# A change to a kernel

A Trainium2 kernel in raw Bass. Each change is traced through the code before it is run; then its result is given, and at the end why.

## The inputs

From the reference program:

~~~python
kernel_name = 'mk_sandwich_d2_jaxref_r8_48b1c0'
~~~

The reference program's inputs, by name, type and shape:

~~~text
L0_attn_x: float32 [2, 1024, 128]
L0_attn_mem: float32 [64, 128]
L0_attn_wq: float32 [128, 128]
L0_attn_wk: float32 [128, 128]
L0_attn_wv: float32 [128, 128]
L0_attn_wo: float32 [128, 128]
L0_attn_w1: float32 [512, 128]
L0_attn_b1: float32 [512]
L0_attn_w2: float32 [128, 512]
L0_attn_b2: float32 [128]
L0_attn_lin1: float32 [128, 128]
L0_attn_lin2: float32 [128, 128]
L0_attn_alpha: float32 []
L0_attn_theta: float32 []
L0_ffn_router_w: float32 [8, 128]
L0_ffn_Wg: float32 [8, 352, 128]
L0_ffn_Wu: float32 [8, 352, 128]
L0_ffn_Wd: float32 [8, 128, 352]
L1_attn_Wd_q_w: float32 [128, 64]
L1_attn_Wd_q_b: float32 [64]
L1_attn_Wu_q_w: float32 [64, 128]
L1_attn_Wu_q_b: float32 [128]
L1_attn_Wq_r_w: float32 [64, 128]
L1_attn_Wq_r_b: float32 [128]
L1_attn_Wk_r_w: float32 [128, 128]
L1_attn_Wk_r_b: float32 [128]
L1_attn_Wd_kv_w: float32 [128, 64]
L1_attn_Wd_kv_b: float32 [64]
L1_attn_Wu_k_w: float32 [64, 128]
L1_attn_Wu_k_b: float32 [128]
L1_attn_Wu_v_w: float32 [64, 128]
L1_attn_Wu_v_b: float32 [128]
L1_attn_Wo_w: float32 [128, 128]
L1_attn_Wo_b: float32 [128]
L1_ffn_W_r: float32 [128, 128]
L1_ffn_W_k: float32 [128, 128]
L1_ffn_W_v: float32 [128, 128]
L1_ffn_mu_r: float32 [128]
L1_ffn_mu_k: float32 [128]
~~~

## The kernel

This version passes the check below. Parts that the changes do not touch are left out, as marked.

~~~python
from contextlib import ExitStack
import numpy as np
import concourse.bass as bass
from concourse import mybir
F32 = mybir.dt.float32
BF16 = mybir.dt.bfloat16
U32 = mybir.dt.uint32
ALU = mybir.AluOpType
ACT = mybir.ActivationFunctionType
AX = mybir.AxisListType
P = 128
B, S, D = 2, 1024, 128
# ... lines 13 to 16 left out
TOK = B * S
TT = TOK // P
# ... lines 19 to 21 left out
KW = P + WIN
PADC = P * (T0 + 1)
E, TOPK, I = 8, 2, 352
# ... lines 25 to 30 stand in the diff
          ("w1T", HID), ("w2", HID), ("w2T", HID)]
PACK_B = [("lin1T", D), ("lin2T", D), ("routerT", E), ("expert_no", E),
          ("WgT", E * I), ("WuT", E * I), ("WdT", E * I // P * D)]
PACK_C = [("Wdown", D), ("Wuq", D), ("Wqr", D), ("Wqr_sw", D), ("Wuk", D), ("Wkr", D), ("Wkr_sw", D), ("Wuv", D),
# ... lines 35 to 43 left out
class Count:
    def __init__(self, sem):
        self.sem, self.n = sem, 0
    def add(self, ins):
        self.n += 1
        ins.then_inc(self.sem, 1)
        return self.n
def build(nc, packA, packB, packC, x_in, mem, out):
# ... lines 52 to 55 left out
    with ctx:
        def sb(name, shape, dt=F32, c=ctx):
            return c.enter_context(nc.sbuf_tensor(name, shape, dt))
        def sem(name):
            return ctx.enter_context(nc.semaphore(name))
# ... lines 61 to 63 left out
        def w(name):
            for off, t in held:
                if name in off:
                    a, n = off[name]
                    return t[:, a:a + n]
        ident = w("ident")
        idb = sb("idb", [P, P], BF16)
        X = sb("X", [P, TT, D])
        Y = sb("Y", [P, TT, D])
        stats, mv = sb("y_stats", [P, TT, 6]), sb("y_mv", [P, TT, 2])
        epsc = sb("epsc", [P, 1])
        ps = ctx.enter_context(nc.psum_tensor("ps", [P, 8, NB], F32))
        loaded_a, loaded_b, loaded_c, loaded_x = sem("loaded_a"), sem("loaded_b"), sem("loaded_c"), sem("loaded_x")
        y_summed, y_stats_done = sem("y_summed"), sem("y_stats_done")
        norm_sems = {n: sem("rn_" + n) for n in NORM_SEMS}
        def y_statistics(k):
            return RowStatistics(stats, mv, y_summed, y_stats_done, TT * k)
        first_layer(nc, sem, w, ident, idb, ps, X, Y, y_statistics(0), epsc, WA, WB, packA, packB, x_in, mem,
                    loaded_a, loaded_b, loaded_x)
# ... lines 83 to 95 stand in the diff
    for t in range(tiles):
        dve.wait_ge(chain.sem, last - tiles + 1 + t)
        n = chain.add(dve.bn_aggr(mv[:, t, :], stats[:, t, :]))
    return n
class RowStatistics:
    def __init__(self, stats, mv, summed, done, base):
        self.stats, self.mv, self.summed, self.done, self.base = stats, mv, summed, done, base
# ... lines 103 to 106 left out
    def results(self, dve, j):
        for t in range(4 * j, 4 * j + 4):
            dve.wait_ge(self.summed, self.base + t + 1)
            dve.bn_aggr(self.mv[:, t, :], self.stats[:, t, :]).then_inc(self.done, 1)
    def block(self, dve, src, j):
        self.sums(dve, src, j)
        self.results(dve, j)
    def wait_all(self, dve):
# ... lines 115 to 225 stand in the diff
    with ExitStack() as c0:
        def sb(name, shape, dt=F32):
            return c0.enter_context(nc.sbuf_tensor(name, shape, dt))
# ... lines 229 to 233 left out
        with ExitStack() as c:
            def sbi(name, shape, dt=F32):
                return c.enter_context(nc.sbuf_tensor(name, shape, dt))
            XR = sbi("XR", [P, T0, D])
            XN = sbi("XN", [P, T0, D])
# ... lines 239 to 243 left out
            stats, mv = sbi("stats", [P, T0, 6]), sbi("mv", [P, T0, 2])
            std, rstd = sbi("std", [P, T0, 1]), sbi("rstd", [P, T0, 1])
# ... lines 246 to 249 left out
            mem_in, dve_done, var_ready, std_ready = (sem("mem_in"), sem("l0_dve_done"), sem("l0_var_ready"),
                                                      sem("l0_std_ready"))
            x_padded = sem("x_padded")
            xn_ready, turned, xt_ready = sem("l0_xn_ready"), sem("l0_turned"), sem("l0_xt_ready")
# ... lines 254 to 261 left out
                def _(sp):
                    sp.dma_start(XR[NPM:P, 0, :], x_in[0:NPM, :]).then_inc(loaded_x, 16)
                    sp.dma_start(XR[:, 1:8, :], x_in[NPM:NPM + 7 * P, :].rearrange("(t p) d -> p t d", p=P)).then_inc(loaded_x, 16)
                    sp.dma_start(XR[0:NPM, 8, :], x_in[S - NPM:S, :]).then_inc(loaded_x, 16)
                    sp.dma_start(XR[:, 9:T0, :], x_in[S:TOK, :].rearrange("(t p) d -> p t d", p=P)).then_inc(loaded_x, 16)
                    for t, a, b in OWN:
                        sp.dma_start(XR[a:b, t, :], mem).then_inc(loaded_x, 16)
                        sp.dma_start(XN[a:b, t, :], mem).then_inc(mem_in, 16)
                    sp.dma_start(X[:, :, :], x_in.rearrange("(t p) d -> p t d", p=P)).then_inc(x_in_ready, 16)
                    sp.dma_start(WB[:, :], packB).then_inc(loaded_b, 16)
# ... lines 272 to 284 left out
                    def then(ins):
                        pool.wait_ge(cast, casts.add(ins))
# ... lines 287 to 380 left out
                    def turn(j):
                        if j >= 2:
                            pe.wait_ge(xt_ready, j - 1)
                        for t in range(4 * j, min(4 * j + 4, T0)):
                            pe.wait_ge(xn_ready, t + 1)
                            ins = pe.transpose(ps[:, j % 2, P * (t % 4):P * (t % 4 + 1)], XN[:, t, :], ident)
                        ins.then_inc(turned, 1)
# ... lines 388 to 423 left out
            SB = (0, 1)
# ... lines 425 to 595 left out
                def _(pool):
                    for g in range(T0):
                        if g:
                            pool.wait_ge(q["sums_done"], 2 * g)
                        pool.wait_ge(q["err_ready"], g + 1)
                        pool.tensor_tensor(errsum[:, :], errsum[:, :], err[:, :], ALU.add).then_inc(q["sums_done"], 1)
                        pool.wait_ge(q["dz_ready"], g + 1)
                        pool.tensor_tensor(dzsum[:, :], dzsum[:, :], dz[:, :], ALU.add).then_inc(q["sums_done"], 1)
        updated_mlp(nc, sem, w, ident, ps, XT, OT, dzsum, errsum, G1, G2, Y, y_stat, loaded_b)
def updated_mlp(nc, sem, w, ident, ps, XT, OT, dzsum, errsum, G1, G2, Y, y_stat, loaded_b):
    with ExitStack() as c:
        def sb(name, shape, dt=F32):
            return c.enter_context(nc.sbuf_tensor("um_" + name, shape, dt))
# ... lines 609 to 617 left out
        dve_done, bsum_ready, g2t_ready, g2s_ready, new_ready = (sem("um_dve_done"), sem("um_bsum_ready"),
                                                                 sem("um_g2t_ready"), sem("um_g2s_ready"), sem("um_new_ready"))
        z_ready, h_ready, swa_psum, swa_ready, mem_psum, mem_ready = (sem("um_z_ready"), sem("um_h_ready"), sem("um_swa_psum"),
                                                                      sem("um_swa_ready"), sem("um_mem_psum"), sem("um_mem_ready"))
        g_psum, tanh_ready, mg_ready, turned, y_ready = (sem("um_g_psum"), sem("um_tanh_ready"), sem("um_mg_ready"),
                                                         sem("um_turned"), sem("um_y_ready"))
        a_done = sem("um_a_done")
        NJ = TOK // NB
        cols = [SM * (j // 2) + NPM + NB * (j % 2) for j in range(NJ)]
        with nc.Block() as block:
# ... lines 628 to 722 left out
            def _(act):
                def y_of(j):
                    act.wait_ge(turned, j + 1)
                    act.activation(Y[:, 4 * j:4 * j + 4, :], ps[:, 6, :].rearrange("p (t d) -> p t d", d=D), ACT.Copy,
                                   scale=0.5).then_inc(y_ready, 1)
                act.wait_ge(new_ready, 4)
                for j in range(NJ):
# ... lines 730 to 742 left out
                    act.activation(t1[:, :], ps[:, 6, :], ACT.Tanh, scale=0.5).then_inc(tanh_ready, 1)
                    act.wait_ge(g_psum, 2 * j + 2)
                    act.activation(t2[:, :], ps[:, 7, :], ACT.Tanh, scale=0.5).then_inc(tanh_ready, 1)
                y_of(NJ - 1)
                act.wait_ge(y_ready, NJ)
def wait(eng, sem, value):
# ... lines 749 to 801 stand in the diff
        comb = nc.dram_tensor("comb", [NJ, E, 4, P], F32, kind="Internal").ap()
        sg, cw, h = sb("sg", [P, 2, NB]), sb("cw", [P, 2, NB]), sb("h", [P, 2, NB])
        yT = sb("yT", [P, NB])
        ct_psum, ct_out, comb_out, cb_ready, gu_ready, silu_ready, cw_ready, mixed, h_ready, down_done, yt_out, turned, y_out = (
            sem("ex_" + n) for n in ("ct_psum ct_out comb_out cb_ready gu_ready silu_ready cw_ready mixed h_ready down_done yt_out "
                                     "turned y_out").split())
        GB, UB, YB, TB = 0, 2, 6, 7
# ... lines 809 to 821 left out
            return NC * i + (ch - 4 if ch >= 4 else ch - 2 if ch < 2 else ch - 4) + 1
# ... lines 823 to 829 stand in the diff
                    wait(pe, silu_ready, n - 1)
# ... lines 831 to 839 left out
                def turn(i):
                    wait(pe, yt_out, i + 1)
                    if isinstance(i, int) and i == 0:
                        pe.wait_ge(ct_out, 1)
                    wait(pe, y_out, i)
                    for n in range(4):
                        ins = pe.transpose(ps[:, TB, P * n:P * (n + 1)], yT[:, P * n:P * (n + 1)], ident)
                    ins.then_inc(turned, 1)
# ... lines 848 to 853 stand in the diff
                            down(i - 1, NC + ch - 2)
                        if ch == 3 and not first:
                            turn(i - 1)
# ... lines 857 to 861 left out
                    down(NJ - 1, ch)
# ... lines 863 to 868 stand in the diff
                    wait(act, down_done, NC * (i + 1))
                    wait(act, turned, i)
                    act.activation(yT[:, :], ps[:, YB, :], ACT.Copy).then_inc(yt_out, 1)
                def y_of(i):
                    wait(act, turned, i + 1)
# ... lines 874 to 888 left out
                sum_out(NJ - 1)
# ... lines 890 to 895 stand in the diff
                        e, _ = owners(ch)
                        wait(pool, silu_ready, n + 1)
                        wait(pool, cb_ready, 16 * (E * i + e + 1))
                        wait(pool, h_ready, n - 1)
                        pool.tensor_tensor(cw[:, ch % 2, :], sg[:, ch % 2, :], CB[:, e, :], ALU.mult).then_inc(cw_ready, 1)
                body(0)
                with pool.Fori(1, NJ) as i:
# ... lines 903 to 908 stand in the diff
                        _, rest = owners(ch)
                        wait(dve, cw_ready, n + 1)
                        if rest:
                            e, a, b = rest
                            wait(dve, silu_ready, n + 1)
                            wait(dve, cb_ready, 16 * (E * i + e + 1))
# ... lines 915 to 930 left out
                y_stat.block(dve, Y, NJ - 1)
# ... lines 932 to 937 stand in the diff
                sp.wait_ge(comb_out, 16 * NJ)
                def body(i):
                    for e in range(E):
                        wait(sp, cb_ready, 16 * (E * i + e))
                        wait(sp, h_ready, NC * (i - 1) + last_chunk(e) + 1)
                        src = comb[bass.ds(i, 1), e, :, :].rearrange("o t p -> (o t p)")
                        sp.dma_start(CB[:, e, :], src.partition_broadcast(P)).then_inc(cb_ready, 16)
# ... lines 945 to 951 stand in the diff
    NR, MR = 9 * DH1, 96
    KR = MR + 3
    NQ = 3
    with ExitStack() as c0:
        def sb(name, shape, dt=F32):
            return c0.enter_context(nc.sbuf_tensor("sa_" + name, shape, dt))
        VA = sb("VA", [P, NG, KC, 4, DH1 + 1])
        ATT = sb("ATT", [P, B, KC, 4, 4 * DH1])
# ... lines 960 to 965 stand in the diff
        stacked, st_ready, zeroed = sem("sa_stacked"), sem("sm_st_ready"), sem("sm_zeroed")
        NSTACK = 2 * 3
        IT = 4 * KC + 4
        def stack_rows(pool, n):
            for k, (dst, a, b, value) in enumerate(((QS, 64, MR, 0.0), (KS, 64, MR, 0.0), (KS, MR, KR, 1.0))):
                pool.wait_ge(rows_set, 1 + 3 * n + k)
                pool.memset(dst[a:b, n, :, :], value).then_inc(rows_set, 1)
        def stack(sp, g):
            wait(sp, stacked, 16 * NSTACK * g)
            if not (isinstance(g, int) and g < NQ):
                sp.wait_ge(st_ready, 2 * (IT * (g - NQ + 1) + 3))
            for i in range(3):
                rows = slice(3 * DH1 * i, 3 * DH1 * (i + 1))
                q_i = parts_q[i, bass.ds(DH1 * g, DH1), :].unsqueeze(0).to_broadcast([3, DH1, 4 * S])
                for dst, src in ((QS, q_i), (KS, parts_k[:, bass.ds(DH1 * g, DH1), :])):
                    sp.dma_start(dst[rows, bass.ds(g % NQ, 1), :, :].rearrange("r o h n -> r (o h n)"), src).then_inc(stacked, 16)
# ... lines 982 to 991 stand in the diff
                sem("sp_" + n) for n in "qk_ready first_part rest_ready second_part split".split())
            NJ = TOK // NB
# ... lines 994 to 999 stand in the diff
                    pool.memset(VG[:, :, :, :], 0.0).then_inc(zeroed, 1)
                    pool.memset(MS[:, :, :, :], 0.0).then_inc(zeroed, 1)
                    pool.wait_ge(zeroed, 2)
                @block.tensor
                def _(pe):
                    def down(j):
# ... lines 1006 to 1012 stand in the diff
# ... lines 1013 to 1027 left out
                def _(act):
                    def compressed(j):
# ... lines 1030 to 1036 stand in the diff
                        for k in range(2):
# ... lines 1038 to 1040 left out
                            act.activation(SPL[:, j % 2, k, 0, :], qk[:, u % 2, :], ACT.Copy).then_inc(first_part, 1)
                            act.wait_ge(rest_ready, u + 1)
                            act.activation(SPL[:, j % 2, k, 1, :], rest[:, u % 2, :], ACT.Copy).then_inc(second_part, 1)
                @block.vector
                def _(dve):
                    chain = Count(dve_done)
                    def third_part(u):
# ... lines 1048 to 1053 stand in the diff
                        cos, sin = w("cos")[:, pos], w("sin")[:, pos]
                        for k, (bank, psum, read, bs) in enumerate((((1, 2, 3), q_psum, q_read, ("b_uq", "b_qr", "b_qr_sw")),
# ... lines 1056 to 1076 left out
                        for n in range(4):
                            ins = dve.tensor_tensor(VA[:, 4 * b:4 * b + 4, kc + n, :, 0:DH1],
# ... lines 1079 to 1087 left out
                def _(sp):
                    for j in range(NJ):
                        b, pos = j // 2, slice(NB * (j % 2), NB * (j % 2 + 1))
                        for k, parts in enumerate((parts_q, parts_k)):
                            sp.wait_ge(split, 2 * j + k + 1)
                            dst = parts[:, D // 4 * b:D // 4 * (b + 1), :].rearrange("i r (h n) -> (r h) i n", h=4)
                            sp.dma_start(dst[:, :, pos], SPL[:, j % 2, k, :, :]).then_inc(parts_out[j % 2], 16)
                        if j == 1:
                            sp.wait_ge(parts_out[0], 16 * 2)
                            sp.wait_ge(parts_out[1], 16 * 2)
# ... lines 1098 to 1104 stand in the diff
        (st_used, pv_done, s_ready, smax_done, ms_ready, vg_ready, ou_ready, turned, small_done,
         rd_ready) = (sem("sm_" + n) for n in
                              "st_used pv_done s_ready smax_done ms_ready vg_ready ou_ready turned small_done rd_ready".split())
# ... lines 1108 to 1139 left out
        with nc.Block() as block:
            @block.sync
            def _(sp):
                for k in range(2):
                    sp.wait_ge(parts_out[k], 16 * TOK // NB)
                for g in range(1, NQ):
                    sp.wait_ge(rows_set, 1 + 3 * (g + 1))
                    stack(sp, g)
                with sp.Fori(NQ, NG) as g:
                    stack(sp, g)
            @block.gpsimd
            def _(pool):
                def values(g):
                    wait(pool, pv_done, SLOTS * g)
                    pool.tensor_copy(VG[:, :, :, 0:DH1 + 1],
                                     VA[:, bass.ds(g, 1), :, :, :].rearrange("p o k h d -> p (o k) h d")).then_inc(vg_ready, 1)
                values(0)
                pool.wait_ge(vg_ready, 1)
                for n in range(1, NQ):
                    stack_rows(pool, n)
                pool.wait_ge(rows_set, 1 + 3 * NQ)
                with pool.Fori(1, NG) as g:
                    values(g)
# ... lines 1163 to 1202 left out
                def turn(g, n):
                    wait(pe, ou_ready, 2 * g + n + 1)
                    for qt in range(4):
                        ins = pe.transpose(ps[:, PV + n, P * qt:P * (qt + 1)], OU[:, NB * n + P * qt:NB * n + P * (qt + 1)], ident)
                    ins.then_inc(turned, 1)
# ... lines 1208 to 1238 left out
            def _(act):
# ... lines 1240 to 1247 left out
                def body(g, first, last):
                    s = 0
                    for k, (kind, kc, h) in enumerate(items(last)):
# ... lines 1251 to 1254 left out
                        for n in range(2):
                            act.wait_ge(st_ready, at + n)
                            wait(act, pv_done, SLOTS * g + 4 * (kc - 2) + 2 * (n + 1))
                            act.activation(PR[:, kc % 2, h, NB * n:NB * (n + 1)], ps[:, ST + n, :], ACT.Exp,
                                           scale=SCALE).then_inc(st_used, 1)
# ... lines 1260 to 1271 left out
            def _(dve):
# ... lines 1273 to 1278 left out
                def split_maxima(g, h):
                    par, base = h % 2, 4 * (4 * g + h)
# ... lines 1281 to 1316 left out
                body(NG - 1, False, True)
# ... lines 1318 to 1324 stand in the diff
            def _(pe):
                for j in range(TT // 4):
# ... lines 1327 to 1337 left out
            def _(act):
                for j in range(TT // 4):
                    act.wait_ge(t_ready, j + 1)
                    wait(act, o_ready, j - 1)
                    act.activation(attT[:, j % 2, :, :], ps[:, j % 2, :].rearrange("p (t d) -> p t d", d=P), ACT.Copy).then_inc(t_out, 1)
            @block.vector
            def _(dve):
                for j in range(TT // 4):
                    dve.wait_ge(o_ready, j + 1)
                    dve.tensor_tensor(Y[:, 4 * j:4 * j + 4, :], ps[:, 2 + j % 2, :].rearrange("p (t d) -> p t d", d=D),
                                      w("b_o_row").unsqueeze(1).to_broadcast([P, 4, D]), ALU.add).then_inc(y_ready, 1)
# ... lines 1349 to 1359 stand in the diff
        r, kr, ka, o = sb("r", [P, 2, NB]), sb("kr", [P, 2, NB]), sb("ka", [P, 2, NB]), sb("o", [P, 2, NB])
        one_minus, shifted, zero, mixed = sem("cm_one_minus"), sem("cm_shifted"), sem("cm_zero"), sem("cm_mixed")
        rk_ready, r_out, k_out, ka_ready, v_ready, o_ready, turned, y_ready = (
            sem("cm_" + n) for n in "rk_ready r_out k_out ka_ready v_ready o_ready turned y_ready".split())
        with nc.Block() as block:
            @block.vector
            def _(dve):
                dve.tensor_scalar(om[:, 0:1], w("mu_r"), -1.0, 1.0, ALU.mult, ALU.add).then_inc(one_minus, 1)
                dve.tensor_scalar(om[:, 1:2], w("mu_k"), -1.0, 1.0, ALU.mult, ALU.add).then_inc(one_minus, 1)
                dve.wait_ge(zero, 4)
                def mix(j):
                    cols = slice(NB * j, NB * (j + 1))
                    for n, (mu, p, x) in enumerate((("mu_r", pr, xr), ("mu_k", pk, xk))):
# ... lines 1373 to 1378 stand in the diff
                    dve.wait_ge(k_out, j + 1)
                    wait(dve, v_ready, j - 1)
                    dve.tensor_tensor(ka[:, j % 2, :], kr[:, j % 2, :], kr[:, j % 2, :], ALU.mult).then_inc(ka_ready, 1)
# ... lines 1382 to 1385 left out
                    wait(dve, turned, j - 1)
                    dve.tensor_tensor(o[:, j % 2, :], r[:, j % 2, :], ps[:, 4 + j % 2, :], ALU.mult).then_inc(o_ready, 1)
                    if j >= 2:
                        dve.wait_ge(y_ready, j - 1)
                        y_stat.block(dve, Y, j - 2)
# ... lines 1391 to 1402 stand in the diff
                    pe.wait_ge(mixed, 2 * (j + 1))
                    wait(pe, r_out, j - 1)
# ... lines 1405 to 1410 stand in the diff
                    wait(pe, y_ready, j - 1)
                    for n in range(4):
                        ins = pe.transpose(ps[:, 6 + j % 2, P * n:P * (n + 1)], o[:, j % 2, P * n:P * (n + 1)], ident)
                    ins.then_inc(turned, 1)
                for j in range(NJ):
# ... lines 1416 to 1420 left out
                    if j:
                        turn(j - 1)
                turn(NJ - 1)
            @block.scalar
# ... lines 1425 to 1430 stand in the diff
                def y_of(j):
                    act.wait_ge(turned, j + 1)
# ... lines 1433 to 1440 stand in the diff
                    act.activation(kr[:, j % 2, :], ps[:, 2 + j % 2, :], ACT.Relu).then_inc(k_out, 1)
                    wait(act, o_ready, j - 1)
                    act.activation(r[:, j % 2, :], ps[:, j % 2, :], ACT.Sigmoid).then_inc(r_out, 1)
                    if j + 2 < NJ:
                        shift(j + 2)
# ... lines 1446 to 1452 stand in the diff
        a = np.asarray(parts[name])
# ... lines 1454 to 1457 left out
def _layout(x):
    def col(v):
        return np.asarray(v).reshape(-1, 1)
    def rows(v, n=P):
# ... lines 1462 to 1495 left out
    cc = {
# ... lines 1497 to 1527 left out
~~~

## The check

Each version is built for the chip and then run in the instruction-level simulator with its race detector on. The run must end, and the outputs must be finite and agree with the reference within bounds. A version can fail by a data race, a semaphore race, a deadlock, NaN or inf, wrong values, a read of memory that it has not written, or a refusal by the build. The simulator fills memory that was never written with NaN and refuses most reads of bytes that still belong to an earlier tile.

## Change 1, to the kernel above

~~~diff
--- before.py
+++ after.py
@@ -25,6 +25,7 @@
 NH1, DH1 = 16, 8
 DC = 64
 NB = 512
+NJT = TOK // NB
 EPS = 1e-5
 PACK_A = [("woT", D), ("wqT", D), ("wkT", D), ("wvT", D), ("ident", P), ("headmask", NH0), ("b1row", HID),
           ("b2row", D), ("alpha", 1), ("theta", 1), ("b1col", HC), ("b2col", 1), ("ones", 1), ("masks", 3 * KW), ("ones3", P),
@@ -83,13 +84,11 @@
         WC = sb("WC", [P, nC])
         held.append((offC, WC))
         XNT = sb("XNT", [P, TOK])
-        residual_norm(nc, norm_sems, ident, ps, X, Y, mv, XNT, epsc, 0)
-        experts(nc, sem, w, ident, ps, XNT, Y, y_statistics(1), loaded_b, WC, packC, loaded_c)
-        residual_norm(nc, norm_sems, ident, ps, X, Y, mv, XNT, epsc, 1)
-        second_attention(nc, sem, w, ident, idb, ps, XNT, Y, y_statistics(2), loaded_c)
-        residual_norm(nc, norm_sems, ident, ps, X, Y, mv, XNT, epsc, 2)
-        channel_mix(nc, sem, w, ident, ps, XNT, Y, y_statistics(3))
-        residual_norm(nc, norm_sems, ident, ps, X, Y, mv, None, epsc, 3, out)
+        def norm(number, c, banks, out=None):
+            return ResidualNorm(nc, c, norm_sems, ident, ps, X, Y, y_statistics(number), XNT, epsc, number, banks, out)
+        experts(nc, sem, w, ident, ps, XNT, Y, norm, y_statistics(1), loaded_b, WC, packC, loaded_c)
+        second_attention(nc, sem, w, ident, idb, ps, XNT, Y, norm, y_statistics(2), loaded_c)
+        channel_mix(nc, sem, w, ident, ps, XNT, Y, norm, y_statistics(3), out)
 def norm_statistics(dve, chain, src, tiles, stats, mv):
     for t in range(tiles):
         last = chain.add(dve.bn_stats(stats[:, t, :], src[:, t, :]))
@@ -115,111 +114,123 @@
         dve.wait_ge(self.done, self.base + TT)
 NORM_SEMS = {"std_ready": TT // 4, "factors": TT // 2, "std2_ready": TT // 4, "factors2": TT // 2, "xp_ready": TT, "x_summed": TT, "x_stats": TT,
              "x_ready": TT // 4, "xn_ready": TT - 4, "xn_last": 4, "turned": TT // 4, "evac": TT // 4, "stored": 0}
-def residual_norm(nc, sems, ident, ps, X, Y, mv, XNT, epsc, number, out=None):
-    NJ = TT // 4
-    with ExitStack() as c:
+class ResidualNorm:
+    def __init__(self, nc, c, sems, ident, ps, X, Y, y_stat, XNT, epsc, number, banks, out=None):
         def sb(name, shape, dt=F32):
             return c.enter_context(nc.sbuf_tensor("r%d_" % number + name, shape, dt))
-        std, rstd, shift = sb("std", [P, TT, 1]), sb("rstd", [P, TT, 1]), sb("shift", [P, TT, 1])
-        stats2, mv2 = sb("stats2", [P, TT, 6]), sb("mv2", [P, TT, 2])
-        std2, rstd2, shift2 = sb("std2", [P, TT, 1]), sb("rstd2", [P, TT, 1]), sb("shift2", [P, TT, 1])
-        XP = sb("XP", [P, TT, D])
-        XN = sb("XN", [P, TT, D])
-        def at_least(eng, name, value):
-            eng.wait_ge(sems[name], NORM_SEMS[name] * number + value)
-        block = c.enter_context(nc.Block())
-        four = [slice(4 * j, 4 * j + 4) for j in range(NJ)]
-        @block.vector
-        def _(dve):
-            own = RowStatistics(stats2, mv2, sems["x_summed"], sems["x_stats"], TT * number)
-            def factors(j, src, std, rstd, shift, deviation, ready):
-                at_least(dve, deviation, j + 1)
-                dve.reciprocal(rstd[:, four[j], :], std[:, four[j], :]).then_inc(sems[ready], 1)
-                at_least(dve, ready, 2 * j + 1)
-                dve.scalar_tensor_tensor(out=shift[:, four[j], :], in0=src[:, four[j], 0:1], scalar=-1.0, in1=rstd[:, four[j], :],
-                                         op0=ALU.mult, op1=ALU.mult).then_inc(sems[ready], 1)
-            def factors_y(j):
-                factors(j, mv, std, rstd, shift, "std_ready", "factors")
-            def sum_x(j):
-                for t in range(4 * j, 4 * j + 4):
-                    dve.scalar_tensor_tensor(out=XP[:, t, :], in0=Y[:, t, :], scalar=rstd[:, t, :], in1=X[:, t, :],
-                                             op0=ALU.mult, op1=ALU.add).then_inc(sems["xp_ready"], 1)
-                at_least(dve, "xp_ready", 4 * j + 4)
-                own.block(dve, XP, j)
-            def factors_x(j):
-                factors(j, mv2, std2, rstd2, shift2, "std2_ready", "factors2")
-            for j in range(NJ):
-                factors_y(j)
-            for j in range(NJ):
-                if out is None:
-                    sum_x(j)
-                    if j:
-                        factors_x(j - 1)
-                else:
-                    at_least(dve, "xp_ready", 4 * j + 4)
-                    dve.tensor_tensor(X[:, four[j], :], X[:, four[j], :], XP[:, four[j], :], ALU.add).then_inc(sems["x_ready"], 1)
-            if out is None:
-                factors_x(NJ - 1)
-                at_least(dve, "factors2", 2 * NJ)
-                for t in range(4 * (NJ - 1), TT):
-                    dve.tensor_scalar(XN[:, t, :], XP[:, t, :], rstd2[:, t, :], shift2[:, t, :], ALU.mult,
-                                      ALU.add).then_inc(sems["xn_last"], 1)
-        @block.scalar
-        def _(act):
-            def scaled(dst, src, scale, bias, ready):
-                for t in range(4 * j, 4 * j + 4):
-                    act.activation(dst[:, t, :], src[:, t, :], ACT.Identity, bias=bias[:, t, :], scale=scale[:, t, :]).then_inc(sems[ready], 1)
-            for j in range(NJ):
-                act.activation(std[:, four[j], :], mv[:, four[j], 1:2], ACT.Sqrt, bias=epsc[:, :]).then_inc(sems["std_ready"], 1)
-            if out is not None:
-                for j in range(NJ):
-                    at_least(act, "factors", 2 * j + 2)
-                    scaled(XP, Y, rstd, shift, "xp_ready")
+        self.sems, self.ident, self.ps, self.X, self.Y, self.XNT, self.epsc = sems, ident, ps, X, Y, XNT, epsc
+        self.number, self.banks, self.out, self.y_stat, self.mv = number, banks, out, y_stat, y_stat.mv
+        self.std, self.rstd, self.shift = sb("std", [P, TT, 1]), sb("rstd", [P, TT, 1]), sb("shift", [P, TT, 1])
+        self.XP = sb("XP", [P, TT, D])
+        if out is None:
+            self.mv2 = sb("mv2", [P, TT, 2])
+            self.own = RowStatistics(sb("stats2", [P, TT, 6]), self.mv2, sems["x_summed"], sems["x_stats"], TT * number)
+            self.std2, self.rstd2, self.shift2 = sb("std2", [P, TT, 1]), sb("rstd2", [P, TT, 1]), sb("shift2", [P, TT, 1])
+            self.XN = sb("XN", [P, TT, D])
+    def at_least(self, eng, name, value):
+        eng.wait_ge(self.sems[name], NORM_SEMS[name] * self.number + value)
+    def factors(self, dve, j, src, std, rstd, shift, deviation, ready):
+        g = slice(4 * j, 4 * j + 4)
+        self.at_least(dve, deviation, j + 1)
+        dve.reciprocal(rstd[:, g, :], std[:, g, :]).then_inc(self.sems[ready], 1)
+        self.at_least(dve, ready, 2 * j + 1)
+        dve.scalar_tensor_tensor(out=shift[:, g, :], in0=src[:, g, 0:1], scalar=-1.0, in1=rstd[:, g, :],
+                                 op0=ALU.mult, op1=ALU.mult).then_inc(self.sems[ready], 1)
+    def factors_y(self, dve, j):
+        self.factors(dve, j, self.mv, self.std, self.rstd, self.shift, "std_ready", "factors")
+    def factors_x(self, dve, j):
+        self.factors(dve, j, self.mv2, self.std2, self.rstd2, self.shift2, "std2_ready", "factors2")
+    def sum_x(self, dve, j):
+        for t in range(4 * j, 4 * j + 4):
+            dve.scalar_tensor_tensor(out=self.XP[:, t, :], in0=self.Y[:, t, :], scalar=self.rstd[:, t, :], in1=self.X[:, t, :],
+                                     op0=ALU.mult, op1=ALU.add).then_inc(self.sems["xp_ready"], 1)
+        self.at_least(dve, "xp_ready", 4 * j + 4)
+        self.own.block(dve, self.XP, j)
+    def vector(self, dve):
+        for j in range(NJT):
+            self.factors_y(dve, j)
+        for j in range(NJT):
+            self.sum_x(dve, j)
+            if j:
+                self.factors_x(dve, j - 1)
+        self.factors_x(dve, NJT - 1)
+        self.at_least(dve, "factors2", 2 * NJT)
+        for t in range(TT - 4, TT):
+            dve.tensor_scalar(self.XN[:, t, :], self.XP[:, t, :], self.rstd2[:, t, :], self.shift2[:, t, :], ALU.mult,
+                              ALU.add).then_inc(self.sems["xn_last"], 1)
+    def deviation_y(self, act, j):
+        g = slice(4 * j, 4 * j + 4)
+        act.wait_ge(self.y_stat.done, self.y_stat.base + 4 * j + 4)
+        act.activation(self.std[:, g, :], self.mv[:, g, 1:2], ACT.Sqrt, bias=self.epsc[:, :]).then_inc(self.sems["std_ready"], 1)
+    def deviation_x(self, act, j):
+        g = slice(4 * j, 4 * j + 4)
+        self.at_least(act, "x_stats", 4 * j + 4)
+        act.activation(self.std2[:, g, :], self.mv2[:, g, 1:2], ACT.Sqrt, bias=self.epsc[:, :]).then_inc(self.sems["std2_ready"], 1)
+    def scaled(self, act, j, dst, src, scale, bias, ready):
+        for t in range(4 * j, 4 * j + 4):
+            act.activation(dst[:, t, :], src[:, t, :], ACT.Identity, bias=bias[:, t, :], scale=scale[:, t, :]).then_inc(self.sems[ready], 1)
+    def xnt_of(self, act, j):
+        self.at_least(act, "turned", j + 1)
+        act.activation(self.XNT[:, NB * j:NB * (j + 1)], self.ps[:, self.banks[j], :], ACT.Copy).then_inc(self.sems["evac"], 1)
+    def scalar(self, act, after):
+        for j in range(NJT):
+            self.deviation_y(act, j)
+        self.deviation_x(act, 0)
+        for j in range(NJT):
+            if j + 1 < NJT:
+                self.deviation_x(act, j + 1)
+                self.at_least(act, "factors2", 2 * j + 2)
+                self.scaled(act, j, self.XN, self.XP, self.rstd2, self.shift2, "xn_ready")
+            if j:
+                self.xnt_of(act, j - 1)
+                after(j - 1)
+        self.xnt_of(act, NJT - 1)
+        after(NJT - 1)
+    def gpsimd(self, pool):
+        for j in range(NJT):
+            g = slice(4 * j, 4 * j + 4)
+            self.at_least(pool, "factors", 2 * j + 2)
+            self.at_least(pool, "xp_ready", 4 * j + 4)
+            pool.tensor_tensor(self.X[:, g, :], self.XP[:, g, :], self.shift[:, g, :].to_broadcast([P, 4, D]),
+                               ALU.add).then_inc(self.sems["x_ready"], 1)
+        self.at_least(pool, "x_ready", NJT)
+    def turn(self, pe, j):
+        for n in range(4):
+            t = 4 * j + n
+            if j < NJT - 1:
+                self.at_least(pe, "xn_ready", t + 1)
             else:
-                def deviation(j):
-                    at_least(act, "x_stats", 4 * j + 4)
-                    act.activation(std2[:, four[j], :], mv2[:, four[j], 1:2], ACT.Sqrt, bias=epsc[:, :]).then_inc(sems["std2_ready"], 1)
-                deviation(0)
-                for j in range(NJ):
-                    if j + 1 < NJ:
-                        deviation(j + 1)
-                    if j + 1 < NJ:
-                        at_least(act, "factors2", 2 * j + 2)
-                        scaled(XN, XP, rstd2, shift2, "xn_ready")
-                    if j:
-                        at_least(act, "turned", j)
-                        act.activation(XNT[:, NB * (j - 1):NB * j], ps[:, j - 1, :], ACT.Copy).then_inc(sems["evac"], 1)
-                at_least(act, "turned", NJ)
-                act.activation(XNT[:, NB * (NJ - 1):NB * NJ], ps[:, NJ - 1, :], ACT.Copy).then_inc(sems["evac"], 1)
-                at_least(act, "evac", NJ)
-        @block.gpsimd
-        def _(pool):
-            if out is None:
-                for j in range(NJ):
-                    at_least(pool, "factors", 2 * j + 2)
-                    at_least(pool, "xp_ready", 4 * j + 4)
-                    pool.tensor_tensor(X[:, four[j], :], XP[:, four[j], :], shift[:, four[j], :].to_broadcast([P, 4, D]),
-                                       ALU.add).then_inc(sems["x_ready"], 1)
-                at_least(pool, "x_ready", NJ)
-        @block.tensor
-        def _(pe):
-            if out is None:
-                for t in range(TT):
-                    if t < TT - 4:
-                        at_least(pe, "xn_ready", t + 1)
-                    else:
-                        at_least(pe, "xn_last", t + 1 - (TT - 4))
-                    ins = pe.transpose(ps[:, t // 4, P * (t % 4):P * (t % 4 + 1)], XN[:, t, :], ident)
-                    if t % 4 == 3:
-                        ins.then_inc(sems["turned"], 1)
-        @block.sync
-        def _(sp):
-            if out is not None:
-                rows = out.rearrange("(t p) d -> p t d", p=P)
-                for j in range(NJ):
-                    at_least(sp, "x_ready", j + 1)
-                    sp.dma_start(rows[:, four[j], :], X[:, four[j], :]).then_inc(sems["stored"], 16)
-                at_least(sp, "stored", 16 * NJ)
+                self.at_least(pe, "xn_last", n + 1)
+            ins = pe.transpose(self.ps[:, self.banks[j], P * n:P * (n + 1)], self.XN[:, t, :], self.ident)
+        ins.then_inc(self.sems["turned"], 1)
+    def last_scalar(self, act):
+        for j in range(NJT):
+            self.deviation_y(act, j)
+        for j in range(NJT // 2):
+            self.at_least(act, "factors", 2 * j + 2)
+            self.scaled(act, j, self.XP, self.Y, self.rstd, self.shift, "xp_ready")
+    def last_vector(self, dve):
+        self.at_least(dve, "x_ready", 0)
+        for j in range(NJT):
+            self.factors_y(dve, j)
+        for j in range(NJT // 2):
+            for t in range(TT // 2 + 4 * j, TT // 2 + 4 * j + 4):
+                self.at_least(dve, "factors", 2 * (t // 4) + 2)
+                dve.tensor_scalar(self.XP[:, t, :], self.Y[:, t, :], self.rstd[:, t, :], self.shift[:, t, :], ALU.mult,
+                                  ALU.add).then_inc(self.sems["xn_ready"], 1)
+            self.last_sum(dve, j, "xp_ready", 4 * j + 4)
+        for j in range(NJT // 2):
+            self.last_sum(dve, NJT // 2 + j, "xn_ready", 4 * j + 4)
+    def last_sum(self, dve, j, name, count):
+        g = slice(4 * j, 4 * j + 4)
+        self.at_least(dve, name, count)
+        dve.tensor_tensor(self.X[:, g, :], self.X[:, g, :], self.XP[:, g, :], ALU.add).then_inc(self.sems["x_ready"], 1)
+    def store(self, sp):
+        rows = self.out.rearrange("(t p) d -> p t d", p=P)
+        for j in range(NJT):
+            self.at_least(sp, "x_ready", j + 1)
+            sp.dma_start(rows[:, 4 * j:4 * j + 4, :], self.X[:, 4 * j:4 * j + 4, :]).then_inc(self.sems["stored"], 16)
+        self.at_least(sp, "stored", 16 * NJT)
 def first_layer(nc, sem, w, ident, idb, ps, X, Y, y_stat, epsc, WA, WB, packA, packB, x_in, mem,
                 loaded_a, loaded_b, loaded_x):
     SCALE = 1.0 / float(np.sqrt(DH0).astype(np.float32))
@@ -749,53 +760,17 @@
     if isinstance(value, int) and value <= 0:
         return
     eng.wait_ge(sem, value)
-def experts(nc, sem, w, ident, ps, XNT, Y, y_stat, loaded_b, WC, packC, loaded_c):
+def experts(nc, sem, w, ident, ps, XNT, Y, norm, y_stat, loaded_b, WC, packC, loaded_c):
     with ExitStack() as c:
         def sb(name, shape, dt=F32):
             return c.enter_context(nc.sbuf_tensor("ex_" + name, shape, dt))
+        n0 = norm(0, c, (0, 1, 2, 3))
+        comb_ready = sem("ex_comb_ready")
         L, M8, I8 = sb("L", [P, TT, E]), sb("M8", [P, TT, 8]), sb("I8", [P, TT, 8], U32)
         IF = sb("IF", [P, TT, 2])
         dd, ee, dn, w1, w2 = (sb(n, [P, TT, 1]) for n in ("dd", "ee", "dn", "w1", "w2"))
         c1, c2, C1, C2, COMB = (sb(n, [P, TT, E]) for n in ("c1", "c2", "C1", "C2", "COMB"))
         dve_done, logits_ready, d_ready, e_ready = sem("ex_dve_done"), sem("ex_logits_ready"), sem("ex_d_ready"), sem("ex_e_ready")
-        with nc.Block() as block:
-            @block.sync
-            def _(sp):
-                sp.dma_start(WC[:, :], packC).then_inc(loaded_c, 16)
-            @block.tensor
-            def _(pe):
-                pe.wait_ge(loaded_b, 16)
-                for t in range(TT):
-                    ins = pe.matmul(ps[:, 0, E * t:E * (t + 1)], XNT[:, P * t:P * (t + 1)], w("routerT"), start=True, stop=True)
-                ins.then_inc(logits_ready, 1)
-            @block.scalar
-            def _(act):
-                act.wait_ge(d_ready, 1)
-                act.activation(ee[:, :, :], dd[:, :, :], ACT.Exp).then_inc(e_ready, 1)
-            @block.vector
-            def _(dve):
-                chain = Count(dve_done)
-                def then(ins):
-                    dve.wait_ge(dve_done, chain.add(ins))
-                dve.wait_ge(logits_ready, 1)
-                then(dve.tensor_copy(L[:, :, :], ps[:, 0, 0:TT * E].rearrange("p (t e) -> p t e", e=E)))
-                for t in range(TT):
-                    n = chain.add(dve.max(M8[:, t, :], L[:, t, :]))
-                dve.wait_ge(dve_done, n)
-                for t in range(TT):
-                    n = chain.add(dve.max_index(I8[:, t, :], M8[:, t, :], L[:, t, :]))
-                then(dve.tensor_tensor(dd[:, :, :], M8[:, :, 1:2], M8[:, :, 0:1], ALU.subtract))
-                dve.nop().then_inc(d_ready, 1)
-                dve.wait_ge(e_ready, 1)
-                then(dve.tensor_scalar(dn[:, :, :], ee[:, :, :], 1.0, None, ALU.add))
-                then(dve.reciprocal(w1[:, :, :], dn[:, :, :]))
-                then(dve.tensor_tensor(w2[:, :, :], ee[:, :, :], w1[:, :, :], ALU.mult))
-                then(dve.tensor_copy(IF[:, :, :], I8[:, :, 0:2]))
-                no = w("expert_no").unsqueeze(1).to_broadcast([P, TT, E])
-                for k, (cc, CC, ww) in enumerate(((c1, C1, w1), (c2, C2, w2))):
-                    then(dve.tensor_tensor(cc[:, :, :], IF[:, :, k:k + 1].to_broadcast([P, TT, E]), no, ALU.is_equal))
-                    then(dve.tensor_tensor(CC[:, :, :], cc[:, :, :], ww[:, :, :].to_broadcast([P, TT, E]), ALU.mult))
-                then(dve.tensor_tensor(COMB[:, :, :], C1[:, :, :], C2[:, :, :], ALU.add))
         NJ, NC = TOK // NB, E * I // P
         combT = sb("combT", [P, P])
         CB = sb("CB", [P, E, NB])
@@ -823,7 +798,18 @@
         with nc.Block() as block:
             @block.tensor
             def _(pe):
-                pe.transpose(ps[:, TB, 0:P], COMB[:, :, :].rearrange("p t e -> p (t e)"), ident).then_inc(ct_psum, 1)
+                def logits(j):
+                    n0.at_least(pe, "evac", j + 1)
+                    for t in range(4 * j, 4 * j + 4):
+                        ins = pe.matmul(ps[:, TB, E * t:E * (t + 1)], XNT[:, P * t:P * (t + 1)], w("routerT"), start=True, stop=True)
+                    if j == NJT - 1:
+                        ins.then_inc(logits_ready, 1)
+                pe.wait_ge(loaded_b, 16)
+                for j in range(NJT):
+                    n0.turn(pe, j)
+                    if j:
+                        logits(j - 1)
+                logits(NJT - 1)
                 def gate_up(i, ch):
                     n = NC * i + ch
                     x = XNT[:, bass.ds(NB * i, NB)]
@@ -848,6 +834,9 @@
                 def body(i, first):
                     for ch in range(NC):
                         gate_up(i, ch)
+                        if ch == 1 and first:
+                            pe.wait_ge(comb_ready, 1)
+                            pe.transpose(ps[:, TB, 0:P], COMB[:, :, :].rearrange("p t e -> p (t e)"), ident).then_inc(ct_psum, 1)
                         if ch >= 2:
                             down(i, ch - 2)
                         elif not first:
@@ -863,6 +852,9 @@
                 turn(NJ - 1)
             @block.scalar
             def _(act):
+                n0.scalar(act, lambda j: None)
+                act.wait_ge(d_ready, 1)
+                act.activation(ee[:, :, :], dd[:, :, :], ACT.Exp).then_inc(e_ready, 1)
                 act.wait_ge(ct_psum, 1)
                 act.activation(combT[:, :], ps[:, TB, 0:P], ACT.Copy).then_inc(ct_out, 1)
                 def sum_out(i):
@@ -890,6 +882,7 @@
                 y_of(NJ - 1)
             @block.gpsimd
             def _(pool):
+                n0.gpsimd(pool)
                 def body(i):
                     for ch in range(NC):
                         n = NC * i + ch
@@ -903,6 +896,30 @@
                     body(i)
             @block.vector
             def _(dve):
+                n0.vector(dve)
+                chain = Count(dve_done)
+                def then(ins):
+                    dve.wait_ge(dve_done, chain.add(ins))
+                dve.wait_ge(logits_ready, 1)
+                then(dve.tensor_copy(L[:, :, :], ps[:, TB, 0:TT * E].rearrange("p (t e) -> p t e", e=E)))
+                for t in range(TT):
+                    n = chain.add(dve.max(M8[:, t, :], L[:, t, :]))
+                dve.wait_ge(dve_done, n)
+                for t in range(TT):
+                    n = chain.add(dve.max_index(I8[:, t, :], M8[:, t, :], L[:, t, :]))
+                then(dve.tensor_tensor(dd[:, :, :], M8[:, :, 1:2], M8[:, :, 0:1], ALU.subtract))
+                dve.nop().then_inc(d_ready, 1)
+                dve.wait_ge(e_ready, 1)
+                then(dve.tensor_scalar(dn[:, :, :], ee[:, :, :], 1.0, None, ALU.add))
+                then(dve.reciprocal(w1[:, :, :], dn[:, :, :]))
+                then(dve.tensor_tensor(w2[:, :, :], ee[:, :, :], w1[:, :, :], ALU.mult))
+                then(dve.tensor_copy(IF[:, :, :], I8[:, :, 0:2]))
+                no = w("expert_no").unsqueeze(1).to_broadcast([P, TT, E])
+                for k, (cc, CC, ww) in enumerate(((c1, C1, w1), (c2, C2, w2))):
+                    then(dve.tensor_tensor(cc[:, :, :], IF[:, :, k:k + 1].to_broadcast([P, TT, E]), no, ALU.is_equal))
+                    then(dve.tensor_tensor(CC[:, :, :], cc[:, :, :], ww[:, :, :].to_broadcast([P, TT, E]), ALU.mult))
+                then(dve.tensor_tensor(COMB[:, :, :], C1[:, :, :], C2[:, :, :], ALU.add))
+                dve.nop().then_inc(comb_ready, 1)
                 def body(i, first, last):
                     for ch in range(NC):
                         n = NC * i + ch
@@ -932,6 +949,7 @@
                 y_stat.wait_all(dve)
             @block.sync
             def _(sp):
+                sp.dma_start(WC[:, :], packC).then_inc(loaded_c, 16)
                 sp.wait_ge(ct_out, 1)
                 for j in range(NJ):
                     sp.dma_start(comb[j, :, :, :].rearrange("e t p -> t e p"), combT[4 * E * j:4 * E * (j + 1), :]).then_inc(comb_out, 16)
@@ -945,7 +963,7 @@
                 for i in range(NJ):
                     body(i)
                 sp.wait_ge(cb_ready, 16 * E * NJ)
-def second_attention(nc, sem, w, ident, idb, ps, XNT, Y, y_stat, loaded_c):
+def second_attention(nc, sem, w, ident, idb, ps, XNT, Y, norm, y_stat, loaded_c):
     NG = B * NH1 // 4
     KC = S // P
     SCALE = 1.0 / float(np.sqrt(np.float32(NH1 + DC + DC)))
@@ -960,6 +978,7 @@
         parts_q = nc.dram_tensor("parts_q", [3, NG * DH1, 4 * S], BF16, kind="Internal").ap()
         parts_k = nc.dram_tensor("parts_k", [3, NG * DH1, 4 * S], BF16, kind="Internal").ap()
         QS, KS = sb("QS", [P, NQ, 4, S], BF16), sb("KS", [P, NQ, 4, S], BF16)
+        SPL = sb("SPL", [P, 2, 2, 3, NB], BF16)
         rows_set, parts_out = sem("sa_rows_set"), (sem("sa_parts_out0"), sem("sa_parts_out1"))
         VG = sb("VG", [P, KC, 4, 32])
         MS = sb("MS", [P, 2, KC, KR], BF16)
@@ -982,10 +1001,10 @@
         with ExitStack() as c:
             def sbi(name, shape, dt=F32):
                 return c.enter_context(nc.sbuf_tensor("sp_" + name, shape, dt))
+            n1 = norm(1, c, (7, 6, 5, 4))
             CT = sbi("CT", [P, 2, NB])
             r1, r2, r3 = (sbi(n, [P, NB]) for n in ("r1", "r2", "r3"))
             qk, rest = sbi("qk", [P, 2, NB]), sbi("rest", [P, 2, NB])
-            SPL = sbi("SPL", [P, 2, 2, 3, NB], BF16)
             ct_psum, ct_ready, q_psum, k_psum, v_psum, q_read, k_read, v_read, dve_done = (
                 sem("sp_" + n) for n in "ct_psum ct_ready q_psum k_psum v_psum q_read k_read v_read dve_done".split())
             qk_ready, first_part, rest_ready, second_part, split = (
@@ -994,6 +1013,7 @@
             with nc.Block() as block:
                 @block.gpsimd
                 def _(pool):
+                    n1.gpsimd(pool)
                     pool.memset(VA[:, :, :, :, DH1:DH1 + 1], 1.0).then_inc(rows_set, 1)
                     stack_rows(pool, 0)
                     pool.wait_ge(rows_set, 4)
@@ -1006,7 +1026,13 @@
                         wait(pe, ct_ready, j)
                         pe.matmul(ps[:, 0, :], w("Wdown"), XNT[:, NB * j:NB * (j + 1)], start=True, stop=True).then_inc(ct_psum, 1)
                     pe.wait_ge(loaded_c, 16)
+                    n1.turn(pe, 0)
+                    n1.turn(pe, 1)
+                    n1.at_least(pe, "evac", 1)
                     down(0)
+                    n1.turn(pe, 2)
+                    n1.turn(pe, 3)
+                    n1.at_least(pe, "evac", NJT)
                     for j in range(NJ):
                         x, ct = XNT[:, NB * j:NB * (j + 1)], CT[:, j % 2, :]
                         if j + 1 < NJ:
@@ -1030,7 +1056,7 @@
                         act.wait_ge(ct_psum, j + 1)
                         wait(act, v_psum, j - 1)
                         act.activation(CT[:, j % 2, :], ps[:, 0, :], ACT.Identity, bias=w("b_down")).then_inc(ct_ready, 1)
-                    compressed(0)
+                    n1.scalar(act, lambda j: compressed(0) if j == 1 else None)
                     for j in range(NJ):
                         if j + 1 < NJ:
                             compressed(j + 1)
@@ -1048,6 +1074,7 @@
                         dve.wait_ge(second_part, u + 1)
                         dve.tensor_tensor(SPL[:, (u // 2) % 2, u % 2, 2, :], rest[:, u % 2, :], SPL[:, (u // 2) % 2, u % 2, 1, :],
                                           ALU.subtract).then_inc(split, 1)
+                    n1.vector(dve)
                     dve.wait_ge(rows_set, 1)
                     for j in range(NJ):
                         pos = slice(NB * (j % 2), NB * (j % 2 + 1))
@@ -1098,7 +1125,7 @@
                             sp.wait_ge(rows_set, 1 + 3)
                             stack(sp, 0)
         PR = sb("PR", [P, 2, 4, S])
-        OU = sb("OU", [P, S])
+        OU = XNT[:, 0:S]
         MX = sb("MX", [P, 4, KC, 2])
         NM, R1, R2 = sb("NM", [P, KC]), sb("R1", [P, KC]), sb("R2", [P, KC])
         RD = sb("RD", [P, KC, 4])
@@ -1318,7 +1345,7 @@
                 for n in range(2):
                     divide(NG - 1, n)
                 dve.wait_ge(rd_ready, 4 * NG)
-        attT = sb("attT", [P, 2, 4, P])
+        attT = XNT[:, S:2 * S].rearrange("p (j t d) -> p j t d", j=2, d=P)
         t_ready, t_out, o_ready, y_ready = sem("so_t_ready"), sem("so_t_out"), sem("so_o_ready"), sem("so_y_ready")
         with nc.Block() as block:
             @block.tensor
@@ -1349,11 +1376,13 @@
                     dve.wait_ge(y_ready, j + 1)
                     y_stat.block(dve, Y, j)
                 y_stat.wait_all(dve)
-def channel_mix(nc, sem, w, ident, ps, XNT, Y, y_stat):
+def channel_mix(nc, sem, w, ident, ps, XNT, Y, norm, y_stat, out):
     NJ = TOK // NB
     with ExitStack() as c:
         def sb(name, shape, dt=F32):
             return c.enter_context(nc.sbuf_tensor("cm_" + name, shape, dt))
+        n2 = norm(2, c, (4, 5, 6, 7))
+        n3 = norm(3, c, None, out)
         om = sb("om", [P, 2])
         pr, pk = sb("pr", [P, TOK]), sb("pk", [P, TOK])
         xr, xk = sb("xr", [P, TOK]), sb("xk", [P, TOK])
@@ -1373,6 +1402,7 @@
                         dve.wait_ge(shifted, 2 * j + n + 1)
                         dve.scalar_tensor_tensor(out=x[:, cols], in0=XNT[:, cols], scalar=w(mu), in1=p[:, cols],
                                                  op0=ALU.mult, op1=ALU.add).then_inc(mixed, 1)
+                n2.vector(dve)
                 mix(0)
                 mix(1)
                 for j in range(NJ):
@@ -1391,12 +1421,13 @@
                 for j in (NJ - 2, NJ - 1):
                     dve.wait_ge(y_ready, j + 1)
                     y_stat.block(dve, Y, j)
-                y_stat.wait_all(dve)
+                n3.last_vector(dve)
             @block.gpsimd
             def _(pool):
                 for b in range(B):
                     for dst in (pr, pk):
                         pool.memset(dst[:, S * b:S * b + 1], 0.0).then_inc(zero, 1)
+                n2.gpsimd(pool)
             @block.tensor
             def _(pe):
                 def rk(j):
@@ -1405,6 +1436,8 @@
                     wait(pe, k_out, j - 1)
                     pe.matmul(ps[:, j % 2, :], w("W_rT"), xr[:, NB * j:NB * (j + 1)], start=True, stop=True)
                     pe.matmul(ps[:, 2 + j % 2, :], w("W_kT"), xk[:, NB * j:NB * (j + 1)], start=True, stop=True).then_inc(rk_ready, 1)
+                for j in range(NJT):
+                    n2.turn(pe, j)
                 rk(0)
                 def turn(j):
                     pe.wait_ge(o_ready, j + 1)
@@ -1425,6 +1458,7 @@
             def _(act):
                 def shift(j):
                     first = 1 if j % (S // NB) == 0 else 0
+                    n2.at_least(act, "evac", j + 1)
                     for n, dst in enumerate((pr, pk)):
                         act.activation(dst[:, NB * j + first:NB * (j + 1)], XNT[:, NB * j + first - 1:NB * (j + 1) - 1], ACT.Copy,
                                        scale=om[:, n:n + 1]).then_inc(shifted, 1)
@@ -1433,8 +1467,7 @@
                     act.activation(Y[:, 4 * j:4 * j + 4, :], ps[:, 6 + j % 2, :].rearrange("p (t d) -> p t d", d=D),
                                    ACT.Copy).then_inc(y_ready, 1)
                 act.wait_ge(one_minus, 2)
-                shift(0)
-                shift(1)
+                n2.scalar(act, lambda j: shift(j) if j < 2 else None)
                 for j in range(NJ):
                     act.wait_ge(rk_ready, j + 1)
                     wait(act, ka_ready, j - 1)
@@ -1446,7 +1479,10 @@
                     if j:
                         y_of(j - 1)
                 y_of(NJ - 1)
-                act.wait_ge(y_ready, NJ)
+                n3.last_scalar(act)
+            @block.sync
+            def _(sp):
+                n3.store(sp)
 def _packed(pack, parts):
     cols = []
     for name, n in pack:
~~~

### Trace

**Step 1. Hunks in order.**
- Top: adds `NJT = TOK // NB` = 2048 // 512 = 4; TT = 16.
- Top-level calls: `residual_norm` calls go, `norm(number, c, banks, out)` builds a `ResidualNorm` with `y_statistics(number)`.
- `ResidualNorm`: the same work as methods; the last norm is split between ACT and DVE, with `xp_ready` and `xn_ready`.
- `experts`: n0 on banks 0 to 3, router logits in bank TB = 7, new `comb_ready`, comb transpose after `gate_up(0, 1)`, router vector work moved, WC load moved.
- `second_attention`: n1 on banks 7, 6, 5, 4; SPL moves to the outer stack; OU and attT become views of XNT.
- `channel_mix`: n2 on banks 4 to 7, n3 with `out`; `shift` gains an `evac` wait; SP stores.

**Step 2. Names and semaphore bases.** The call passes `(nc, c, norm_sems, ident, ps, X, Y, y_statistics(number), XNT, epsc, number, banks, out)`, matching the constructor. Tensor names carry `r0_` to `r3_`, so none collide. n3 gets no XN, mv2 or std2; `last_scalar`, `last_vector` and `store` use none of those. Layer k's `y_stat` base is 16k, and norm k waits on base 16k: n1 waits for what experts wrote under `y_statistics(1)`.

**Step 3. Norm core, DVE against ACT.** Can they lock? DVE: `factors_y(0..3)` need `std_ready` 1 to 4, which ACT gives first. Then sum_x(0), sum_x(1), factors_x(0), sum_x(2), factors_x(1), and so on. ACT: deviation_x(0) needs `x_stats` 4; at j=0, deviation_x(1) needs 8, then `factors2` 2. DVE reaches both, since sum_x(1) precedes factors_x(0), which needs only `std2_ready` 1. At j=2, deviation_x(3) needs `x_stats` 16, from sum_x(3), which comes after factors_x(1), whose wait is `std2_ready` 2. At j=3 ACT only evacuates. No cycle arises. In `sum_x`, rstd is read after `factors` 7 in the last trip, so the reciprocals have completed.

**Step 4. experts, PE front.** PE does turn(0), turn(1), logits(0), turn(2), logits(1), turn(3), logits(2), logits(3). logits(0) waits `evac` 1; ACT produces it at j=1, after scaled(1), and that needs nothing later from PE. turn(3) needs `xn_last` 4 from DVE, which needs only deviation_x(3). The final logits wait on `evac` 4, so `gate_up(0, 0)` writes bank 0 after all four banks are evacuated and all of XNT is written. The 16 logits groups are single matmuls on disjoint columns of bank 7; clearing `has_written` there harms nothing because none accumulates. `logits_ready` is on the last matmul, and the Trainium skill (TensorE) states that matmuls complete in order.

**Step 5. experts, the comb transpose.** PE issues gate_up(0,0) and (0,1); the printed wait `wait(pe, silu_ready, n - 1)` has values -1 and 0, so it is skipped. Then PE waits `comb_ready`. Does ACT reach what DVE needs? ACT finishes `n0.scalar`, waits `d_ready`, runs Exp, then waits `ct_psum`. DVE gives `d_ready` after max_index and the subtraction, then gets `e_ready`. The nop that raises `comb_ready` follows `then(...)`, which waits for COMB's completion on `dve_done`; a nop alone would not signal completion, but the wait in front does. L's read of bank 7 also precedes it. ACT then copies combT and turns to silu. PE's third gate_up needs silu 1, and ACT is free to provide it. `turn(0)` waits `yt_out` 1, which ACT raises after the combT copy, before reusing bank 7. Pool and SP wait on later values only. The path closes.

**Step 6. expert weights.** `w("routerT")` follows `loaded_b` on PE; `w("expert_no")` on DVE follows `logits_ready`, hence `loaded_b`. WC is loaded by SP at the start of the block, and PE waits `loaded_c` 16 before the next layer uses it.

**Step 7. second_attention front.** PE: turn(0) to bank 7, turn(1) to 6, `evac` 1, down(0) to bank 0, turn(2), turn(3), `evac` 4. ACT: j=1 runs xnt_of(0); j=2 runs scaled(2), xnt_of(1), then compressed(0), waiting `ct_psum` 1. PE can issue down(0) because `evac` 1 was given at j=1. ACT resumes, xnt_of(2) needs turn(2), whose `xn_ready` 12 was already given. xnt_of(3) needs turn(3), fed by DVE. The projections into banks 1 to 7 begin only after `evac` 4. Pool finishes X before the VA memset; DVE waits `rows_set` 1 only after `n1.vector`, and Pool's waits there need only DVE's earlier increments.

**Step 8. Views of XNT and SPL.** OU takes columns 0 to 1023, attT columns 1024 to 2047. `"p (j t d) -> p j t d"` with j=2, d=128 gives t=4, the old shape [P, 2, 4, P]. XNT's projection readers belong to the previous block; the later blocks need XNT only through OU and attT, and n2 rewrites it before reading. SPL feeds DMAs into parts, whose `parts_out` waits are partly in the next block's SP. With SPL outside the inner stack, PR cannot overlay it. Space: SPL adds 12 KiB beside PR while OU and attT return 8 KiB, so +4 KiB there; the total needs omitted sizes and cannot be formed. The inner stack adds about 17 KiB where PR's 32 KiB does not yet stand.

**Step 9. channel_mix front.** om and the zero memsets come before the norm on their engines. ACT runs shift(0) after xnt_of(0) and shift(1) after xnt_of(1), each waiting `evac` j+1, so the left neighbour column is covered too. DVE's mix follows `shifted`. PE's turns use banks 4 to 7; a write to bank 4 for v comes after `ka_ready`, after `k_out`, which ACT issues only after all evacuations. The transposes into 6 and 7 come later still.

**Step 10. The last norm.** Shared semaphores change producer: `xp_ready` is DVE's in n2 and ACT's in n3; `xn_ready` is ACT's then DVE's; `x_ready` is Pool's then DVE's. Could an n3 increment satisfy an n2 wait? Pool waits `xp_ready` up to 48. DVE first waits `at_least(dve, "x_ready", 0)`, value 12, so Pool has passed those waits and written X; only then come `factors`, which release ACT's increments. PE's `xn_ready` wait up to 36 precedes the y transposes on which DVE's stats depend.
Counts: ACT scales t 0 to 7, `xp_ready` 48+4 and 48+8; DVE scales t 8 to 15, `xn_ready` 36+4 and 36+8. Sums run g 0, 1, 2, 3, and SP waits 13 to 16, then `stored` 64.
`y_stat.wait_all` and the ACT wait on `y_ready` are gone: deviation_y waits on `done`, and factors follow `std_ready`. ACT's reads of its own Y follow DVE's stats through `factors`. DVE waited on every `y_ready`.

**Step 11. Weighing.** No fault stands. The riskiest access is the ACT increment of `xp_ready` in n3 beside Pool's waits in n2, closed by `self.at_least(dve, "x_ready", 0)`. The residual doubt is SBUF space in second_attention and the omitted lines. The forecast is a pass.

Verdict before the run: it passes the check (chance of passing: 82 in 100).

### Result

The version passed the check.

## Why change 1 passed

A near version failed with a data race:

~~~text
RaceCondition: Single-core race (core 0)
READ(X) without proper synchronization with prior op WRITE(X) which is Pool instruction #178, but this READ is only synchronized with Pool instructions through #177.
Prior Instruction I-9195 :  PL TensorTensor wait:S[rn_xp_ready]>=36 out=[dt.float32@X_set:[[2048, 128], [1, 512]]] in=[dt.float32@r2_XP_set:[[2048, 128], [1, 512]], dt.float32@r2_shift_set:[[16, 128], [1, 4], [0, 128]]] op=AluOpType.add  update:S[rn_x_ready]++1
[cut]
~~~

From that version to this one:

~~~diff
--- before.py
+++ after.py
@@ -211,4 +211,5 @@
             self.scaled(act, j, self.XP, self.Y, self.rstd, self.shift, "xp_ready")
     def last_vector(self, dve):
+        self.at_least(dve, "x_ready", 0)
         for j in range(NJT):
             self.factors_y(dve, j)
~~~

The place most easily broken is `X` where norm 2 hands over to norm 3. Both now sit in one block of `channel_mix`. Pool writes `X` in `n2.gpsimd`, and DVE reads and rewrites it in `last_sum`. The old code had a separate `residual_norm` block for each norm.

The near version lacks only `self.at_least(dve, "x_ready", 0)`. Its message names Pool's write with `rn_xp_ready>=36`, which is 16·2 + 4, so group 0 of norm 2, reading `r2_XP`. The READ is ordered only through Pool #177, one short of that write. The reader is cut off; it is likely the `tensor_tensor` in `last_sum`. No printed DVE wait covers Pool's increments there: Pool's own `self.at_least(pool, "x_ready", NJT)` holds back Pool alone.

With the line, DVE waits for 4·3 + 0 = 12. Norms 0, 1 and 2 give four Pool increments each, so 12 means all four writes of norm 2 are complete. DVE's own `x_ready` increments come only afterwards, so none can meet that wait early, and SP's waits 13 to 16 count DVE's sums.

The rule, that a cross-engine read needs proper synchronization with the write before it, comes from the message; the Trainium skill's architecture overview agrees that engines run independently unless a semaphore orders them.

The trace in hindsight. Step 10 decided it: it found the `x_ready` wait at 12 and stated that Pool has then "written X". It gave the line's main purpose as keeping `xp_ready` increments apart, and did not name the read of `X` in `last_sum`, which is what the near version's message concerns. Step 11 chose the wrong access as the riskiest: the near version's message concerns `X`, and DVE's own wait in `sum_x` already held `xp_ready` at 48 before any norm 3 increment, with or without the line. Steps 5, 8 and 9 lean partly on left-out lines (the expert loop's body, the projection block, the attention block and the loop of `channel_mix`). The pass settles, for the build and the simulator, the open doubts about SBUF space and those lines; a run on the chip is not run.

To carry over. When two phases that were in separate blocks are merged into one, check each buffer that one engine writes in the first phase and another reads in the second: the reader needs a wait that covers the writer's write of the bytes it reads, its own or through a chain of semaphores, since the writer's wait on itself orders nothing else.
